# A change to a kernel

A Trainium2 kernel in raw Bass. Each change is traced through the code before it is run; then its result is given, and at the end why.

## The inputs

From the reference program:

~~~python
kernel_name = 'mk_cond_seq_d4_seqx_r4_a32db9'
~~~

The reference program's inputs, by name, type and shape:

~~~text
x: float32 [32, 64, 256]
itok_B_0_15: int32 [32]
itok_B_34_63: int32 [32]
fside_Bx16xSxS_0: float32 [32, 16, 64, 64]
condB_theta: float32 [32]
condB_phi: float32 [32]
itok_B_6_14: int32 [32]
mask_Bx1xSxS_bk0: bool [32, 1, 64, 64]
L0_cond_down_W: float32 [64, 256]
L0_cond_down_b: float32 [64]
L0_cond_up_W: float32 [256, 64]
L0_cond_up_b: float32 [256]
L0_cond_expert_W: float32 [16, 64, 64]
L0_cond_expert_b: float32 [16, 64]
L0_cond_domain_emb: float32 [16, 64]
L0_cond_ln_gamma: float32 [256]
L0_cond_ln_beta: float32 [256]
L1_cond_W_ada: float32 [256, 512]
L1_cond_b_ada: float32 [512]
L1_cond_Wq: float32 [256, 256]
L1_cond_bq: float32 [256]
L1_cond_Wk: float32 [256, 256]
L1_cond_bk: float32 [256]
L1_cond_Wv: float32 [256, 256]
L1_cond_bv: float32 [256]
L1_cond_Wo: float32 [256, 256]
L1_cond_bo: float32 [256]
L1_cond_W1: float32 [256, 1024]
L1_cond_b1: float32 [1024]
L1_cond_W2: float32 [1024, 256]
L1_cond_b2: float32 [256]
L1_cond_g2: float32 [256]
L1_cond_beta2: float32 [256]
L3_cond_ln_g: float32 [256]
L3_cond_ln_b: float32 [256]
L3_cond_subj_emb: float32 [32, 64]
L3_cond_hyp_w1: float32 [64, 128]
L3_cond_hyp_b1: float32 [128]
L3_cond_hyp_w2: float32 [128, 128]
L3_cond_hyp_b2: float32 [128]
L3_cond_sty_w1: float32 [128, 64]
L3_cond_sty_b1: float32 [64]
L3_cond_sty_w2: float32 [64, 512]
L3_cond_sty_b2: float32 [512]
L3_cond_router_w: float32 [256, 8]
L3_cond_exp_w1: float32 [8, 256, 1024]
L3_cond_exp_b1: float32 [8, 1024]
L3_cond_exp_w2: float32 [8, 1024, 256]
L3_cond_exp_b2: float32 [8, 256]
~~~

## The kernel

This version passes the check below. Parts that the changes do not touch are left out, as marked.

~~~python
from contextlib import ExitStack
import numpy as np
import concourse.bass as bass
import concourse.mybir as mybir
F32 = mybir.dt.float32
I32 = mybir.dt.int32
U8 = mybir.dt.uint8
U32 = mybir.dt.uint32
F16 = mybir.dt.float16
ALU = mybir.AluOpType
ACT = mybir.ActivationFunctionType
AX = mybir.AxisListType
P = 128
B, S, D = 32, 64, 256
N = B * S
# ... lines 16 to 21 left out
CT = 512
NCH = N // CT
# ... lines 24 to 26 left out
KD = D // P
# ... lines 28 to 54 left out
        self.sem, self.per, self.start = sem, per, start
    def of(self, c, n):
        return c * self.per + n + self.start
def build(nc, t, out):
    with ExitStack() as ctx:
# ... lines 60 to 63 left out
        def count(name, per):
            return Count(sem(name), per, 0)
        def free(name, per):
            return Count(sem(name), per, 1)
        bank = [ctx.enter_context(nc.psum_tensor(f"bank{i}", [P, 512], F32)) for i in range(8)]
# ... lines 69 to 80 left out
        wq, wk, wv = (w_qkv[:, :, i * D:(i + 1) * D] for i in range(3))
# ... lines 82 to 103 left out
        x1 = carve(P, KD, CT)
# ... lines 105 to 202 left out
        before = sb("before", [P, TT + 1, E])
# ... lines 204 to 254 left out
        up_done, y_ready = count("up_done", 2), free("y_ready", 2)
        xn1_ready, turn1_done = count("xn1_ready", 1), count("turn1_done", 2)
        ada_scaled, x1_ready = count("ada_scaled", 2), count("x1_ready", 2)
        q_done, q_ready = count("q_done", 2), count("q_ready", 2)
        k_done, k0_ready, k1_ready = count("k_done", 2), count("k0_ready", 1), count("k1_ready", 1)
# ... lines 260 to 262 left out
        biased = [free(f"biased{u}", 4) for u in range(2)]
# ... lines 264 to 271 left out
        ctx_ready = [count(f"ctx_ready{u}", 2) for u in range(2)]
        wo_done, x2_ready = free("wo_done", 2), count("x2_ready", 2)
        x2b_ready = count("x2b_ready", 1)
        xn2_ready, turn2_done, h_ready = count("xn2_ready", 1), count("turn2_done", 2), count("h_ready", 2)
        ff1_done, ff_ready = count("ff1_done", KF), count("ff_ready", KF)
        ff2_done, x3_ready = count("ff2_done", 2), count("x3_ready", 2)
        rot_step, odd_ready = count("rot_step", 2), count("odd_ready", 1)
        xn3_ready, turn3_done, h0_ready = count("xn3_ready", 1), count("turn3_done", 2), count("h0_ready", 2)
        style_ready, h3_ready = count("style_ready", 1), count("h3_ready", 1)
# ... lines 281 to 288 stand in the diff
        disp_ready, xs_out = count("disp_ready", 1), count("xs_out", 16 * 2 * TT)
        x_stored, rows_sent = free("x_stored", 16), free("rows_sent", 1)
        stage_in, split_hi, split_lo = count("stage_in", 64), count("split_hi", 4), free("split_lo", 4)
        w_out = free("w_out", 64)
        plan, plan_ready, rest_out = sem("plan"), sem("plan_ready"), sem("rest_out")
        weights_in = sem("weights_in")
        xs_in = [sem(f"xs_in{j}") for j in range(2)]
        turned, xs_f_ready = sem("turned"), sem("xs_f_ready")
        gate_step, gates_ready = sem("gate_step"), sem("gates_ready")
# ... lines 298 to 310 left out
            (w_qkv, t["w_qkv"].rearrange("(k p) n -> p k n", p=P)), (wo, t["wo"].rearrange("(k p) n -> p k n", p=P)),
            (biases, t["biases"].broadcast_to([P, 2, D])), (w1, t["w1"].rearrange("(k p) n -> p k n", p=P)),
            (w2, t["w2"].rearrange("(k p) n -> p k n", p=P)),
            (router, t["router"].rearrange("(k p) n -> p k n", p=P)), (moe_b2, t["moe_b2"]),
        ]
        N_EARLY, N_COND, N_MAIN = 16 * len(early), 16 * len(cond), 16 * len(main)
        block = ctx.enter_context(nc.Block())
        @block.sync
        def _(sp):
# ... lines 320 to 326 stand in the diff
                sp.wait_ge(dom_ready, 1)
                sp.wait_ge(w_step.sem, w_step.of(c, 0))
                _, chosen = nc.values_load_multi_w_load_instructions(
                    dom_at[0:1, bass.ds(c * CB, CB)], engines=[mybir.EngineType.SP], min_val=0, max_val=NDOM - 1)
                for b in range(CB):
                    sp.dma_start(w_raw[:, b, :], t["exp_w"][bass.ds(chosen[b], 1), :, :].rearrange("e a o -> a (e o)")
                                 ).then_inc(w_raw_in.sem, 16)
# ... lines 334 to 344 stand in the diff
                    sp.dma_start(stage[:].rearrange("p (k n) -> p k n", k=KD if q % 2 == 0 else KF),
                                 w_part[bass.ds(c * 2 + q // 2, 1), :, :].rearrange("e (k p) n -> p (e k) n", p=P)
                                 ).then_inc(stage_in.sem, 16)
                    sp.wait_ge(split_lo.sem, split_lo.of(c, q + 1))
# ... lines 349 to 354 stand in the diff
                    sp.dma_start(w_moe[:, bass.ds(e * WE, WE)], w_dram[bass.ds(e, 1), :, :].rearrange("e p n -> p (e n)")
                                 ).then_inc(weights_in, 16)
            sp.wait_ge(w_out.sem, w_out.of(NCH, 0))
            sp.wait_ge(ctx_ready[1].sem, ctx_ready[1].of(NCH, 0))
            sp.dma_start(w_moe[:, 0:WE], w_dram[0]).then_inc(weights_in, 16)
            load_weights(1, FIRST_HALF)
            sp.wait_ge(plan_ready, 1)
            _, rests = nc.values_load_multi_w_load_instructions(
                rest_i[0:1, :], engines=[mybir.EngineType.SP], min_val=0, max_val=E * CAP - P)
            for rest in rests:
                sp.dma_start(xs_dram[bass.ds(rest, P), :], empty[:]).then_inc(rest_out, 16)
            sp.dma_start(xs_dram[E * CAP:E * CAP + P, :], empty[:]).then_inc(rest_out, 16)
            sp.wait_ge(x_stored.sem, x_stored.of(NCH, 0))
            load_weights(FIRST_HALF, E)
            sp.wait_ge(weights_in, 16 * E)
        @block.gpsimd
        def _(pool):
            for free_at_first in (w_step, rows_sent):
                pool.sem_inc(free_at_first.sem, 1)
            def select(c):
                pool.wait_ge(expert_done.sem, expert_done.of(c, 0))
                pool.wait_ge(w_raw_in.sem, w_raw_in.of(c, 16 * CB))
                pool.tensor_tensor(w_sel[:], w_raw[:],
                                   valid[0:A, bass.ds(c * CB, CB)].unsqueeze(2).broadcast_to([A, CB, A]),
                                   ALU.mult).then_inc(w_step.sem, 1)
                pool.tensor_tensor(w_id[:], ident[0:A, 0:A].unsqueeze(1).broadcast_to([A, CB, A]),
                                   invalid[0:A, bass.ds(c * CB, CB)].unsqueeze(2).broadcast_to([A, CB, A]),
                                   ALU.mult).then_inc(w_step.sem, 1)
                pool.wait_ge(w_step.sem, w_step.of(c, 2))
                pool.tensor_tensor(w_sel[:], w_sel[:], w_id[:], ALU.add).then_inc(w_sel_ready.sem, 1)
# ... lines 385 to 392 left out
            def shift_norm(c):
                for k in range(KD):
                    pool.wait_ge(ada_scaled.sem, ada_scaled.of(c, k + 1))
                    if k == 0:
                        pool.wait_ge(wo_done.sem, wo_done.of(c, 0))
                    pool.tensor_tensor(
                        x1[:, k, :].rearrange("p (b s) -> p b s", s=S),
                        ada_t[:, k, :].rearrange("p (b s) -> p b s", s=S),
                        ada[:, KD + k, bass.ds(c * CB, CB)].unsqueeze(2).broadcast_to([P, CB, S]),
                        ALU.add).then_inc(x1_ready.sem, 1)
            def softmax(c):
                for u in range(2):
                    pool.wait_ge(max_ready[u].sem, max_ready[u].of(c, 1))
                    v = sc[u][:].rearrange("p r a h k -> p (r a h) k")
                    pool.tensor_tensor(v, v, sc_max[u][:].unsqueeze(2).broadcast_to([P, 32, S]),
                                       ALU.subtract).then_inc(shifted[u].sem, 1)
                for u in range(2):
                    pool.wait_ge(inv_ready[u].sem, inv_ready[u].of(c, 1))
                    v = sc[u][:].rearrange("p r a h k -> p (r a h) k")
                    pool.tensor_tensor(v, v, sc_inv[u][:].unsqueeze(2).broadcast_to([P, 32, S]),
                                       ALU.mult).then_inc(prob_ready[u].sem, 1)
            def residual(c):
                pool.wait_ge(xn2_ready.sem, xn2_ready.of(c, 1))
                pool.tensor_tensor(x2[:], x2[:], b2[:].unsqueeze(1).broadcast_to([P, TT, D]),
                                   ALU.add).then_inc(x2b_ready.sem, 1)
# ... lines 418 to 436 left out
                            out=xs_dram[:, :], out_offset=bass.IndirectOffsetOnAxis(ap=slot[:, a, i:i + 1], axis=0),
                            in_=disp[:, i, :], in_offset=None).then_inc(xs_out.sem, 16)
                pool.wait_ge(xs_out.sem, xs_out.of(c, 16 * 2 * TT))
                pool.sem_inc(rows_sent.sem, 1)
            pool.wait_ge(setup, SETUP_DOM)
            select(0)
            pool.wait_ge(cond_in, N_COND)
            pool.tensor_scalar(mask_add[:], mask_u8[:], MASKED, None, ALU.mult).then_inc(mask_ready, 1)
            pool.wait_ge(mask_ready, 1)
# ... lines 446 to 461 stand in the diff
            pool.wait_ge(x_stored.sem, x_stored.of(NCH, 0))
            def add_rows(n, j):
                pool.wait_ge(gates_ready, n + 1)
                pool.nop(nofuse=True)
                pool.tensor_copy(ids[j][:], meta[:, bass.ds(n, 1), 0].bitcast(U32)).then_inc(ids_ready, 1)
                pool.wait_ge(ids_ready, n + 1)
                pool.wait_ge(ys_ready, n + 3)
                pool.nop(nofuse=True)
# ... lines 470 to 477 left out
            with pool.Fori(0, TILES // 2) as i:
                for j in range(2):
                    add_rows(i * 2 + j, j)
            if TILES % 2:
                add_rows(TILES - 1, 0)
        @block.scalar
        def _(act):
            def hidden(c):
                act.wait_ge(down_done.sem, down_done.of(c, 1))
                act.activation(hid[:], bank[0][0:A, :], ACT.Gelu, bias=down_b[:, 0:1]).then_inc(hid_ready.sem, 1)
            def split_high(c, q):
# ... lines 489 to 499 stand in the diff
                               scale=parity[:, 1:2]).then_inc(k0_ready.sem, 1)
            def values(c):
                act.wait_ge(v_done.sem, v_done.of(c, 1))
                for s in range(2):
                    act.activation(v_bd[64 * s:64 * s + 64, 0:4, :, s, :].rearrange("p b j d -> p (b j) d"),
                                   bank[0][64 * s:64 * s + 64, :].rearrange("p (j d) -> p j d", d=HD),
                                   ACT.Copy).then_inc(v0_ready.sem, 1)
            def exponentials(c):
# ... lines 508 to 530 left out
            def norm3(c):
                for k in range(KD):
                    act.wait_ge(turn3_done.sem, turn3_done.of(c, k + 1))
                    act.activation(h0[:, k, :], bank[4 + k][:], ACT.Identity, bias=ln_b[:, k:k + 1],
                                   scale=ln_g[:, k:k + 1]).then_inc(h0_ready.sem, 1)
            def style(c):
                act.wait_ge(style_ready.sem, style_ready.of(c, 1))
                for k in range(KD):
                    for b in range(CB):
                        i = k * CB + b
                        ins = act.activation(h3[:, k, S * b:S * b + S], h0[:, k, S * b:S * b + S], ACT.Identity,
                                             bias=in_b[:, i:i + 1], scale=in_a[:, i:i + 1])
                ins.then_inc(h3_ready.sem, 1)
# ... lines 544 to 560 left out
            hidden(0)
            act.wait_ge(setup, SETUP_ANGLES)
            act.activation(sin_t[:], angle[:], ACT.Sin).then_inc(setup_act, 1)
            act.activation(cos_t[:], cos_in[:], ACT.Sin).then_inc(setup_act, 1)
            act.wait_ge(setup_act, 2)
            act.activation(emb[:, 0, :], sin_t[:, 0:B], ACT.Silu).then_inc(setup_act, 1)
            act.activation(emb[:, 1, :], cos_t[:, 0:B], ACT.Silu).then_inc(setup_act, 1)
            act.wait_ge(setup, SETUP_ABS)
            act.activation(soft[:, 1], soft[:, 0], ACT.Exp).then_inc(setup_act, 1)
            act.wait_ge(setup, SETUP_ABS + 1)
# ... lines 571 to 599 stand in the diff
            style(NCH - 1)
            rows(NCH - 1)
            store(NCH - 1)
            def values_of(table, n, count, most):
                _, values = nc.values_load_multi_w_load_instructions(
                    table[0:1, bass.ds(n, count)], engines=[mybir.EngineType.Activation], min_val=0, max_val=most)
                return values
            def load_rows(r, j, e):
                act.wait_ge(weights_in, e * 16 + 16)
                act.dma_start(xs[j][:], xs_dram[bass.ds(r, P), :]).then_inc(xs_in[j], 16)
            def hidden(n, j, e, g):
                act.wait_ge(m1_done, n * 2 + g + 1)
                act.nop(nofuse=True)
                for f in range(4 * g, 4 * g + 4):
                    ins = act.activation(h32[j][:, f, :], bank[2 * j + g][:, P * (f % 4):P * (f % 4) + P], ACT.Relu,
                                         bias=moe_b1[:, bass.ds(e, 1), f], scale=1.0 / W_SCALE)
                ins.then_inc(h32_ready, 1)
# ... lines 617 to 626 left out
            act.wait_ge(rows_sent.sem, rows_sent.of(NCH, 0))
# ... lines 628 to 635 left out
            for n in range(2):
                rows_after(n, n, row_at[n + 2], expert[n + 2])
                hidden(n, n, expert[n], 0)
                hidden(n, n, expert[n], 1)
            with act.Fori(0, TURNS) as i:
                row_at = values_of(tile_ri, i * STEPS + 4, STEPS, E * CAP)
                expert = values_of(tile_ei, i * STEPS + 2, STEPS + 2, E - 1)
                for j in range(STEPS):
                    rows_after(i * STEPS + j + 2, j % 2, row_at[j], expert[j + 2])
                    hidden(i * STEPS + j + 2, j % 2, expert[j], 0)
                    scaled(i * STEPS + j, j % 2)
                    hidden(i * STEPS + j + 2, j % 2, expert[j], 1)
            row_at = values_of(tile_ri, LEFT + 2, TILES - LEFT, E * CAP)
            expert = values_of(tile_ei, LEFT, TILES - LEFT + 2, E - 1)
            for n in range(LEFT, TILES):
                rows_after(n, n % 2, row_at[n - LEFT], expert[n - LEFT + 2])
                hidden(n, n % 2, expert[n - LEFT], 0)
                scaled(n - 2, n % 2)
                hidden(n, n % 2, expert[n - LEFT], 1)
# ... lines 655 to 659 left out
        def _(dve):
            for free_at_first in (y_ready, acc_ready, rows_ready, split_lo, biased[0], biased[1]):
                dve.sem_inc(free_at_first.sem, 1)
            done = [0]
            def step(ins):
                done[0] += 1
                ins.then_inc(setup, 1)
                dve.wait_ge(setup, done[0])
# ... lines 668 to 685 left out
            assert done[0] == SETUP_DOM
            dve.wait_ge(zeroed, 7)
            def split_low(c, q):
                dve.wait_ge(split_hi.sem, split_hi.of(c, q + 1))
                dve.scalar_tensor_tensor(split[:, 1, :], stage[:], W_SCALE, split[:, 0, :], ALU.mult,
                                         ALU.subtract).then_inc(split_lo.sem, 1)
            def stepper(step, c):
                n = [0]
                def vec(ins):
                    n[0] += 1
                    ins.then_inc(step.sem, 1)
                    dve.wait_ge(step.sem, step.of(c, n[0]))
                def finish():
                    assert n[0] == step.per, (n, step.per)
                return vec, finish
# ... lines 701 to 710 left out
                    ins = dve.bn_stats(stats[:, i, :], z[:, i, :])
                vec(ins)
                dve.nop(nofuse=True)
                for i in range(TT):
                    ins = dve.bn_aggr(mv[:, i, :], stats[:, i, :])
                vec(ins)
                rsqrt(vec, TT, 1e-5)
            def normalise(dst, z):
                for i in range(TT):
# ... lines 720 to 739 stand in the diff
                        ins = dve.scalar_tensor_tensor(y[:, i, :], y[:, i, :], mv[:, i, 0:1], gamma0[:],
                                                       ALU.subtract, ALU.mult)
                    vec(ins)
                    for i in range(TT):
                        ins = dve.scalar_tensor_tensor(y[:, i, :], y[:, i, :], rstd[:, i:i + 1], beta0[:],
                                                       ALU.mult, ALU.add)
# ... lines 746 to 751 stand in the diff
                        dve.tensor_tensor(ada_t[:, k, :].rearrange("p (b s) -> p b s", s=S),
                                          bank[k][:].rearrange("p (b s) -> p b s", s=S),
                                          ada[:, k, bass.ds(c * CB, CB)].unsqueeze(2).broadcast_to([P, CB, S]),
                                          ALU.mult).then_inc(ada_scaled.sem, 1)
                def keys():
                    dve.wait_ge(k_done.sem, k_done.of(c, 2))
                    dve.tensor_scalar(k_f[:, 1, 0, :], bank[3][:], bk[:, 1:2], parity[:, 0:1], ALU.add, ALU.mult)
                    dve.tensor_scalar(k_f[:, 1, 1, :], bank[3][:], bk[:, 1:2], parity[:, 1:2], ALU.add,
                                      ALU.mult).then_inc(k1_ready.sem, 1)
                def values():
                    dve.wait_ge(v_done.sem, v_done.of(c, 2))
                    for s in range(2):
                        dve.tensor_copy(v_bd[64 * s:64 * s + 64, 4:8, :, s, :].rearrange("p b j d -> p (b j) d"),
                                        bank[1][64 * s:64 * s + 64, :].rearrange("p (j d) -> p j d", d=HD)
                                        ).then_inc(v1_ready.sem, 1)
                def scores(u):
                    for i, r in enumerate(BANK_ORDER):
                        dve.wait_ge(score_done[u].sem, score_done[u].of(c, i + 1))
                        dve.wait_ge(bias_masked[u].sem, bias_masked[u].of(c, i + 1))
                        v = sc[u][:, r].rearrange("p a h k -> p (a h k)")
                        dve.tensor_tensor(v, bank[r][:], v, ALU.add).then_inc(biased[u].sem, 1)
                    dve.wait_ge(biased[u].sem, biased[u].of(c, 4))
                    dve.tensor_reduce(sc_max[u][:], sc[u][:].rearrange("p r a h k -> p (r a h) k"), AX.X,
                                      ALU.max).then_inc(max_ready[u].sem, 1)
                def sums(u):
                    dve.wait_ge(exp_ready[u].sem, exp_ready[u].of(c, 1))
                    vec(dve.tensor_reduce(sc_sum[u][:], sc[u][:].rearrange("p r a h k -> p (r a h) k"), AX.X, ALU.add))
# ... lines 779 to 785 stand in the diff
                    for g in range(2):
# ... lines 787 to 792 stand in the diff
                    normalise(xn2, x2).then_inc(xn2_ready.sem, 1)
                def rotate():
                    dve.wait_ge(x2b_ready.sem, x2b_ready.of(c, 1))
                    for g in range(2):
                        dve.wait_ge(ff2_done.sem, ff2_done.of(c, g + 1))
                        dve.tensor_tensor(x3[:, 2 * g:2 * g + 2, :], bank[6 + g][:].rearrange("p (n d) -> p n d", d=D),
                                          x2[:, 2 * g:2 * g + 2, :], ALU.add).then_inc(x3_ready.sem, 1)
                    v3 = x3[:].rearrange("p n (i a e) -> p n i a e", a=2, e=2)
                    v4 = x4[:].rearrange("p n (i a e) -> p n i a e", a=2, e=2)
                    cs = cos_t[:, bass.ds(B + c * TT * 2, TT * 2)].rearrange("p (n a) -> p n a", a=2)
                    sn = sin_t[:, bass.ds(B + c * TT * 2, TT * 2)].rearrange("p (n a) -> p n a", a=2)
                    cs = cs.unsqueeze(2).broadcast_to([P, TT, S, 2])
                    sn = sn.unsqueeze(2).broadcast_to([P, TT, S, 2])
                    dve.wait_ge(x3_ready.sem, x3_ready.of(c, 2))
# ... lines 807 to 812 stand in the diff
                def style():
                    dve.wait_ge(h0_ready.sem, h0_ready.of(c, 2))
                    for k in range(KD):
                        for b in range(CB):
                            ins = dve.bn_stats(stats[:, k * CB + b, :], h0[:, k, S * b:S * b + S])
                    vec(ins)
                    dve.nop(nofuse=True)
                    for i in range(KD * CB):
                        ins = dve.bn_aggr(mv[:, i, :], stats[:, i, :])
# ... lines 822 to 834 left out
                def largest(top, hot, values, first):
                    vec(dve.tensor_reduce(top[:], values[:], AX.X, ALU.max))
                    vec(dve.tensor_tensor(cand[:], values[:], wide(top), ALU.is_equal))
# ... lines 838 to 840 left out
                def choose():
# ... lines 842 to 848 left out
                def find_place():
# ... lines 850 to 863 left out
                def fill_rows():
# ... lines 865 to 879 left out
                    dve.tensor_tensor(hot1[:], hot1[:], wide(gate1), ALU.mult)
                    vec(dve.tensor_tensor(hot2[:], hot2[:], wide(gate2), ALU.mult))
                    dve.tensor_tensor(gate[:], hot1[:], hot2[:], ALU.add).then_inc(gate_ready.sem, 1)
                def accumulate():
                    dve.wait_ge(gate_turned.sem, gate_turned.of(c, 1))
                    dve.tensor_copy(gate_f[:], bank[7][0:E, :]).then_inc(gate_f_ready.sem, 1)
                    for g in range(2):
                        dve.wait_ge(b2_done.sem, b2_done.of(c, g + 1))
                        dve.tensor_tensor(x4b[:, 2 * g:2 * g + 2, :],
# ... lines 889 to 896 stand in the diff
            step(dve.tensor_tensor(q_lo[:], q_hi[:], quot[:], ALU.subtract))
            step(dve.tensor_tensor(q_hi[:], q_hi[:], q_lo[:], ALU.subtract))
            step(dve.tensor_tensor(q_lo[:], quot[:], q_hi[:], ALU.subtract))
            step(dve.scalar_tensor_tensor(time_f[:], q_hi[:], -100.0, time_f[:], ALU.mult, ALU.add))
            step(dve.scalar_tensor_tensor(time_f[:], q_lo[:], -100.0, time_f[:], ALU.mult, ALU.add))
            step(dve.scalar_tensor_tensor(time_f[:], time_f[:], 0.01, quot[:], ALU.mult, ALU.add))
            step(dve.tensor_scalar(angle[:, 0:B], time_f[:], 4000.0, freqs[:, 0:1], ALU.mult, ALU.mult))
            step(dve.tensor_scalar(turns[:], angle[:], INV_2PI, ROUND, ALU.mult, ALU.add))
            step(dve.tensor_scalar(turns[:], turns[:], ROUND, None, ALU.subtract))
# ... lines 906 to 911 left out
            assert done[0] == SETUP_ANGLES
# ... lines 913 to 916 left out
            assert done[0] == SETUP_SUB
# ... lines 918 to 921 left out
            assert done[0] == SETUP_SE
# ... lines 923 to 932 left out
            assert done[0] == SETUP_ABS
            dve.wait_ge(setup_act, 5)
            step(dve.tensor_scalar(soft[:, 2], soft[:, 1], 1.0, None, ALU.add))
            step(dve.tensor_scalar(gamma3[:], soft[:, 2], -1.0, None, ALU.add))
            step(dve.tensor_tensor(gamma3[:], soft[:, 1], gamma3[:], ALU.subtract))
            step(dve.scalar_tensor_tensor(gamma3[:], sty[:, 0:KD, :], 0.0, gamma3[:], ALU.max, ALU.add))
            dve.wait_ge(setup_act, 6)
            step(dve.tensor_tensor(gamma3[:], gamma3[:], soft[:, 3], ALU.add))
            step(dve.tensor_scalar(gamma3[:], gamma3[:], 1e-8, None, ALU.add))
            dve.wait_ge(setup_pe, 7)
            for m in range(2 * KD):
                step(dve.tensor_scalar(ada[:, m, :], bank[5][:, B * m:B * m + B], b_ada[:, m:m + 1],
# ... lines 945 to 950 stand in the diff
            split_low(0, 0)
            keys()
            values()
# ... lines 954 to 986 stand in the diff
            planned = [0]
            def plan_step(ins):
                planned[0] += 1
                ins.then_inc(plan, 1)
                dve.wait_ge(plan, planned[0])
            plan_step(dve.tensor_tensor(over[:], seen[:].unsqueeze(2).broadcast_to([P, E, NT]),
                                        tile_m[:].unsqueeze(1).broadcast_to([P, E, NT]), ALU.is_gt))
            plan_step(dve.tensor_reduce(n_tiles[:], over[:], AX.X, ALU.add))
# ... lines 995 to 1018 left out
            accumulate()
            dve.wait_ge(acc_ready.sem, acc_ready.of(NCH, 0))
            dve.wait_ge(w_out.sem, w_out.of(NCH, 0))
# ... lines 1022 to 1044 left out
            with dve.Fori(0, TURNS) as i:
# ... lines 1046 to 1052 left out
        def _(pe):
            for free_at_first in (down_done, expert_done, wo_done, prob_turned[0], prob_turned[1]):
                pe.sem_inc(free_at_first.sem, 1)
            pe.wait_ge(early_in, N_EARLY)
            pe.wait_ge(setup, SETUP_DOM - 1)
            pe.matmul(bank[7][0:A, 0:B], dom_emb[:], hot_dom[:], start=True, stop=False)
            pe.matmul(bank[7][0:A, 0:B], exp_b[:], hot_val[:], start=False, stop=True).then_inc(setup_pe, 1)
            def turn(z, k, first_bank, done):
                for i in range(TT):
                    mm = pe.transpose(bank[first_bank + k][:, P * i:P * i + P], z[:, i, P * k:P * k + P], ident[:])
# ... lines 1063 to 1068 stand in the diff
            def domain_experts(c):
                pe.wait_ge(hid_ready.sem, hid_ready.of(c, 1))
                pe.wait_ge(w_sel_ready.sem, w_sel_ready.of(c, 1))
                pe.nop(nofuse=True)
                for b in range(CB):
                    mm = pe.matmul(bank[1][0:A, S * b:S * b + S], w_sel[:, b, :], hid[:, S * b:S * b + S],
                                   start=True, stop=True)
                mm.then_inc(expert_done.sem, 1)
            def up_projection(c):
                pe.wait_ge(hid2_ready.sem, hid2_ready.of(c, 1))
                for i in range(TT):
                    mm = pe.matmul(bank[2 + i // 2][:, D * (i % 2):D * (i % 2) + D], hid2[:, P * i:P * i + P], up_w[:],
                                   start=True, stop=True)
                    if i % 2:
                        mm.then_inc(up_done.sem, 1)
            def turn1(c):
# ... lines 1085 to 1098 stand in the diff
                    for s in range(2):
                        for k in range(KD):
                            mm = pe.matmul(bank[b // 4][64 * s:64 * s + 64, P * (b % 4):P * (b % 4) + P],
                                           x1[:, k, S * b:S * b + S], wv[:, k, P * s:P * s + P],
                                           start=(k == 0), stop=(k == KD - 1))
                    if b % 4 == 3:
                        mm.then_inc(v_done.sem, 1)
            def scores(c, u):
                if u == 0:
                    pe.wait_ge(k0_ready.sem, k0_ready.of(c, 1))
                    pe.wait_ge(k1_ready.sem, k1_ready.of(c, 1))
                for i, r in enumerate(BANK_ORDER):
                    if u == 1:
                        pe.wait_ge(biased[0].sem, biased[0].of(c, i + 1))
# ... lines 1113 to 1125 left out
            def context(c, u):
                pe.wait_ge(prob_ready[u].sem, prob_ready[u].of(c, 1))
                if u == 0:
                    pe.wait_ge(biased[1].sem, biased[1].of(c, 4))
# ... lines 1130 to 1149 left out
            def output_projection(c):
# ... lines 1151 to 1153 left out
                for g in range(2):
                    for i in range(2):
# ... lines 1156 to 1159 left out
                        for k in range(KD):
                            mm = pe.matmul(bank[6 + g][:, D * i + P * k:D * i + P * k + P], x1[:, k, at:at + P], ident[:],
# ... lines 1162 to 1187 left out
            def turn3(c):
                pe.wait_ge(xn3_ready.sem, xn3_ready.of(c, 1))
                for k in range(KD):
                    turn(xn3, k, 4, turn3_done)
# ... lines 1192 to 1215 left out
            def expert_biases(c):
                pe.wait_ge(gate_f_ready.sem, gate_f_ready.of(c, 1))
                for i in range(TT):
                    mm = pe.matmul(bank[6 + i // 2][:, D * (i % 2):D * (i % 2) + D], gate_f[:, P * i:P * i + P], moe_b2[:],
                                   start=True, stop=True)
                    if i % 2:
                        mm.then_inc(b2_done.sem, 1)
            down_projection(0)
# ... lines 1224 to 1236 left out
            pe.wait_ge(setup_act, 4)
            for m in range(2 * KD):
                for k in range(KD):
                    mm = pe.matmul(bank[5][:, B * m:B * m + B], w_ada[:, k, P * m:P * m + P], emb[:, k, :],
                                   start=(k == 0), stop=(k == KD - 1))
            mm.then_inc(setup_pe, 1)
            domain_experts(0)
            pe.wait_ge(zeroed, 7)
            up_projection(0)
# ... lines 1246 to 1277 stand in the diff
            pe.wait_ge(acc_ready.sem, acc_ready.of(NCH, 0))
            pe.wait_ge(plan_ready, 1)
            def turn_rows(n, j, turn):
                pe.wait_ge(xs_in[j], turn * 16 + 16)
                for k in range(4):
                    mm = pe.transpose(bank[6 + j][:, 64 * k:64 * k + 64].bitcast(F16),
                                      xs[j][:, 64 * k:64 * k + 64].bitcast(F16), ident16[:])
                mm.then_inc(turned, 1)
            def expert_of(n):
# ... lines 1287 to 1327 left out
            with pe.Fori(0, TURNS) as i:
# ... lines 1329 to 1409 left out
~~~

## The check

Each version is built for the chip and then run in the instruction-level simulator with its race detector on. The run must end, and the outputs must be finite and agree with the reference within bounds. A version can fail by a data race, a semaphore race, a deadlock, NaN or inf, wrong values, a read of memory that it has not written, or a refusal by the build. The simulator fills memory that was never written with NaN and refuses most reads of bytes that still belong to an earlier tile.

## Change 1, to the kernel above

~~~diff
--- before.py
+++ after.py
@@ -281,8 +281,8 @@
         logit_done, gap_ready, gap_exp = count("logit_done", 1), count("gap_ready", 1), count("gap_exp", 1)
         gate_ready, gate_turned, gate_f_ready = count("gate_ready", 1), count("gate_turned", 1), count("gate_f_ready", 1)
         b2_done, acc_ready = count("b2_done", 2), free("acc_ready", 2)
-        FIRST_STEPS, SECOND_STEPS = 30, 71
-        first_step, second_step = count("first_step", FIRST_STEPS), count("second_step", SECOND_STEPS)
+        adapter_step, attention_step = count("adapter_step", 28), count("attention_step", 2)
+        second_step = count("second_step", 71)
         picks_ready, rank_done = count("picks_ready", 1), count("rank_done", 1)
         slot_ready = count("slot_ready", 1)
         rows_done, rows_hi, rows_ready = count("rows_done", 2), count("rows_hi", 2), free("rows_ready", 2)
@@ -320,7 +320,7 @@
             sp.sem_inc(w_out.sem, 1)
             for dst, src in early:
                 sp.dma_start(dst[:], src).then_inc(early_in, 16)
-            with sp.Fori(0, NCH) as c:
+            def load_x(c):
                 sp.wait_ge(down_done.sem, down_done.of(c, 0))
                 sp.dma_start(x_f[:], t["x_f"].rearrange("(k p) n -> p k n", p=P)[:, :, bass.ds(c * CT, CT)]
                              ).then_inc(x_f_in.sem, 16)
@@ -334,11 +334,13 @@
                 sp.wait_ge(y_ready.sem, y_ready.of(c, 0))
                 sp.dma_start(x_t[:], t["x_t"].rearrange("(n p) d -> p n d", p=P)[:, bass.ds(c * TT, TT), :]
                              ).then_inc(x_t_in.sem, 16)
+            def load_bias(c):
                 for u in range(2):
                     sp.wait_ge(prob_turned[u].sem, prob_turned[u].of(c, 0))
                     sp.dma_start(sc[u][:].rearrange("p r a h k -> p (r a h k)"),
                                  t["bias"][bass.ds(c * 2 + u, 1), :, :].rearrange("s p n -> (s p) n")
                                  ).then_inc(bias_in[u].sem, 16)
+            def pass_weights(c):
                 for q in range(4):
                     sp.wait_ge(split_lo.sem, split_lo.of(c, q))
                     w_part = t["moe_w1"] if q % 2 == 0 else t["moe_w2"]
@@ -349,6 +351,16 @@
                     sp.dma_start(w_dram[bass.ds(c * 2 + q // 2, 1), :, q % 2 * (WE // 2):(q % 2 + 1) * (WE // 2)]
                                  .rearrange("e p n -> p (e n)"), split[:].rearrange("p h n -> p (h n)")
                                  ).then_inc(w_out.sem, 16)
+            load_x(0)
+            load_bias(0)
+            load_x(1)
+            pass_weights(0)
+            with sp.Fori(0, NCH - 2) as c:
+                load_bias(c + 1)
+                load_x(c + 2)
+                pass_weights(c + 1)
+            load_bias(NCH - 1)
+            pass_weights(NCH - 1)
             def load_weights(first, last):
                 with sp.Fori(first, last) as e:
                     sp.wait_ge(weights_in, e * 16)
@@ -446,16 +458,21 @@
             mask(0)
             pool.wait_ge(cond_ready, 1)
             shift_norm(0)
+            select(1)
+            softmax(0)
             pool.wait_ge(main_in, N_MAIN)
-            softmax(0)
-            with pool.Fori(0, NCH - 1) as c:
-                select(c + 1)
+            def beside(c, adapter):
+                shift_norm(c + 1)
                 mask(c + 1)
                 residual(c)
-                shift_norm(c + 1)
+                if adapter:
+                    select(c + 2)
                 rotate_odd(c)
                 softmax(c + 1)
                 dispatch(c)
+            with pool.Fori(0, NCH - 2) as c:
+                beside(c, True)
+            beside(NCH - 2, False)
             residual(NCH - 1)
             rotate_odd(NCH - 1)
             dispatch(NCH - 1)
@@ -489,11 +506,12 @@
                 act.wait_ge(stage_in.sem, stage_in.of(c, 16 * (q + 1)))
                 act.wait_ge(w_out.sem, w_out.of(c, 16 * q))
                 act.activation(split[:, 0, :], stage[:], ACT.Copy, scale=W_SCALE).then_inc(split_hi.sem, 1)
-            def queries_keys(c):
+            def queries(c):
                 for m in range(KD):
                     act.wait_ge(q_done.sem, q_done.of(c, m + 1))
                     act.activation(q_f[:, m, :], bank[m][:], ACT.Identity, bias=bq4[:, m:m + 1],
                                    scale=0.25).then_inc(q_ready.sem, 1)
+            def keys(c):
                 act.wait_ge(k_done.sem, k_done.of(c, 1))
                 act.activation(k_f[:, 0, 0, :], bank[2][:], ACT.Identity, bias=bkp[:, 0:1], scale=parity[:, 0:1])
                 act.activation(k_f[:, 0, 1, :], bank[2][:], ACT.Identity, bias=bkp[:, 1:2],
@@ -571,29 +589,36 @@
             act.activation(soft[:, 3], soft[:, 2], ACT.Ln).then_inc(setup_act, 1)
             act.wait_ge(main_in, N_MAIN)
             split_high(0, 0)
-            queries_keys(0)
+            queries(0)
+            keys(0)
             values(0)
             split_high(0, 1)
             exponentials(0)
+            hidden(1)
             split_high(0, 2)
             context(0)
             split_high(0, 3)
-            with act.Fori(0, NCH - 1) as c:
-                hidden(c + 1)
-                split_high(c + 1, 0)
+            def beside(c, adapter):
+                queries(c + 1)
                 feed_forward_in(c)
                 feed_forward(c)
+                split_high(c + 1, 0)
+                keys(c + 1)
                 split_high(c + 1, 1)
-                queries_keys(c + 1)
+                values(c + 1)
                 norm3(c)
-                values(c + 1)
+                style(c)
                 split_high(c + 1, 2)
-                style(c)
-                split_high(c + 1, 3)
                 exponentials(c + 1)
                 rows(c)
+                if adapter:
+                    hidden(c + 2)
                 context(c + 1)
                 store(c)
+                split_high(c + 1, 3)
+            with act.Fori(0, NCH - 2) as c:
+                beside(c, True)
+            beside(NCH - 2, False)
             feed_forward_in(NCH - 1)
             feed_forward(NCH - 1)
             norm3(NCH - 1)
@@ -720,20 +745,21 @@
                     ins = dve.tensor_scalar(dst[:, i, :], z[:, i, :], mv[:, i, 0:1], rstd[:, i:i + 1],
                                             ALU.subtract, ALU.mult)
                 return ins
-            def first_half(c):
-                vec, finish = stepper(first_step, c)
+            def adapter(c):
+                vec, finish = stepper(adapter_step, c)
                 def hidden():
                     dve.wait_ge(expert_done.sem, expert_done.of(c, 1))
                     dve.tensor_tensor(hid2[0:A, :].rearrange("p (b s) -> p b s", s=S),
                                       bank[1][0:A, :].rearrange("p (b s) -> p b s", s=S),
                                       add_o[:, bass.ds(c * CB, CB)].unsqueeze(2).broadcast_to([A, CB, S]),
                                       ALU.add).then_inc(hid2_ready.sem, 1)
-                def norms():
+                def residual():
                     dve.wait_ge(x_t_in.sem, x_t_in.of(c, 16))
                     for g in range(2):
                         dve.wait_ge(up_done.sem, up_done.of(c, g + 1))
                         dve.tensor_tensor(y[:, 2 * g:2 * g + 2, :], bank[2 + g][:].rearrange("p (n d) -> p n d", d=D),
                                           x_t[:, 2 * g:2 * g + 2, :], ALU.add).then_inc(y_ready.sem, 1)
+                def norms():
                     dve.wait_ge(y_ready.sem, y_ready.of(c, 2))
                     token_stats(vec, y)
                     for i in range(TT):
@@ -746,6 +772,10 @@
                     vec(ins)
                     token_stats(vec, y)
                     normalise(xn1, y).then_inc(xn1_ready.sem, 1)
+                    finish()
+                return hidden, residual, norms
+            def attention(c):
+                vec, finish = stepper(attention_step, c)
                 def scale_norm():
                     for k in range(KD):
                         dve.wait_ge(turn1_done.sem, turn1_done.of(c, k + 1))
@@ -779,7 +809,7 @@
                     dve.reciprocal(sc_inv[u][:], sc_sum[u][:]).then_inc(inv_ready[u].sem, 1)
                     if u == 1:
                         finish()
-                return hidden, norms, scale_norm, keys, values, scores, sums
+                return scale_norm, keys, values, scores, sums
             def second_half(c):
                 vec, finish = stepper(second_step, c)
                 def residual():
@@ -787,6 +817,7 @@
                         dve.wait_ge(wo_done.sem, wo_done.of(c, g + 1))
                         dve.tensor_tensor(x2[:, 2 * g:2 * g + 2, :], bank[6 + g][:].rearrange("p (n d) -> p n d", d=D),
                                           bo[:].unsqueeze(1).broadcast_to([P, 2, D]), ALU.add).then_inc(x2_ready.sem, 1)
+                def norm2():
                     dve.wait_ge(x2_ready.sem, x2_ready.of(c, 2))
                     token_stats(vec, x2)
                     dve.wait_ge(x_stored.sem, x_stored.of(c, 0))
@@ -807,6 +838,7 @@
                     dve.tensor_tensor(rot[0], v3[:, :, :, :, 0], cs, ALU.mult)
                     vec(dve.tensor_tensor(rot[1], v3[:, :, :, :, 1], sn, ALU.mult))
                     vec(dve.tensor_tensor(v4[:, :, :, :, 0], rot[0], rot[1], ALU.add))
+                def norm3():
                     dve.wait_ge(odd_ready.sem, odd_ready.of(c, 1))
                     token_stats(vec, x4)
                     normalise(xn3, x4).then_inc(xn3_ready.sem, 1)
@@ -889,8 +921,9 @@
                                           bank[6 + g][:].rearrange("p (n d) -> p n d", d=D),
                                           x4[:, 2 * g:2 * g + 2, :], ALU.add).then_inc(acc_ready.sem, 1)
                     finish()
-                return residual, rotate, style, choose, find_place, fill_rows, accumulate
-            hidden, norms, scale_norm, keys, values, scores, sums = first_half(0)
+                return residual, norm2, rotate, norm3, style, choose, find_place, fill_rows, accumulate
+            hidden, residual, norms = adapter(0)
+            scale_norm, keys, values, scores, sums = attention(0)
             step(dve.tensor_copy(time_f[:], time_i[:]))
             step(dve.tensor_scalar(quot[:], time_f[:], 0.01, None, ALU.mult))
             step(dve.tensor_scalar(q_hi[:], quot[:], 4097.0, None, ALU.mult))
@@ -945,6 +978,7 @@
                                        1.0 if m < KD else 0.0, ALU.add, ALU.add))
             dve.drain().then_inc(cond_ready, 1)
             hidden()
+            residual()
             norms()
             scale_norm()
             dve.wait_ge(main_in, N_MAIN)
@@ -954,33 +988,47 @@
             scores(0)
             split_low(0, 1)
             scores(1)
+            hidden, residual, norms = adapter(1)
+            hidden()
             sums(0)
+            residual()
             sums(1)
             split_low(0, 2)
+            norms()
             split_low(0, 3)
-            with dve.Fori(0, NCH - 1) as c:
-                hidden, norms, scale_norm, keys, values, scores, sums = first_half(c + 1)
-                residual, rotate, style, choose, find_place, fill_rows, accumulate = second_half(c)
+            def beside(c, with_adapter):
+                scale_norm, keys, values, scores, sums = attention(c + 1)
+                residual, norm2, rotate, norm3, style, choose, find_place, fill_rows, accumulate = second_half(c)
                 residual()
-                hidden()
+                scale_norm()
+                norm2()
                 split_low(c + 1, 0)
-                norms()
-                scale_norm()
+                keys()
                 split_low(c + 1, 1)
                 rotate()
-                keys()
+                values()
+                norm3()
+                scores(0)
                 style()
-                values()
-                scores(0)
                 split_low(c + 1, 2)
                 scores(1)
-                split_low(c + 1, 3)
                 choose()
+                if with_adapter:
+                    hidden, adapter_residual, norms = adapter(c + 2)
+                    hidden()
                 sums(0)
                 find_place()
+                if with_adapter:
+                    adapter_residual()
                 sums(1)
                 fill_rows()
                 accumulate()
+                if with_adapter:
+                    norms()
+                split_low(c + 1, 3)
+            with dve.Fori(0, NCH - 2) as c:
+                beside(c, True)
+            beside(NCH - 2, False)
             *before_plan, accumulate = second_half(NCH - 1)
             for run_stage in before_plan:
                 run_stage()
@@ -1063,6 +1111,7 @@
                 mm.then_inc(done.sem, 1)
             def down_projection(c):
                 pe.wait_ge(x_f_in.sem, x_f_in.of(c, 16))
+                pe.wait_ge(biased[1].sem, biased[1].of(c, 0))
                 for k in range(KD):
                     mm = pe.matmul(bank[0][0:A, :], down_w[:, k, :], x_f[:, k, :], start=(k == 0), stop=(k == KD - 1))
                 mm.then_inc(down_done.sem, 1)
@@ -1085,14 +1134,17 @@
                 pe.wait_ge(xn1_ready.sem, xn1_ready.of(c, 1))
                 for k in range(KD):
                     turn(xn1, k, 0, turn1_done)
-            def queries_keys(c):
+            def project(c, first_bank, w, done):
+                for m in range(KD):
+                    for k in range(KD):
+                        mm = pe.matmul(bank[first_bank + m][:], w[:, k, P * m:P * m + P], x1[:, k, :],
+                                       start=(k == 0), stop=(k == KD - 1))
+                    mm.then_inc(done.sem, 1)
+            def queries(c):
                 pe.wait_ge(x1_ready.sem, x1_ready.of(c, 2))
-                for base, w, done in ((0, wq, q_done), (2, wk, k_done)):
-                    for m in range(KD):
-                        for k in range(KD):
-                            mm = pe.matmul(bank[base + m][:], w[:, k, P * m:P * m + P], x1[:, k, :],
-                                           start=(k == 0), stop=(k == KD - 1))
-                        mm.then_inc(done.sem, 1)
+                project(c, 0, wq, q_done)
+            def keys(c):
+                project(c, 2, wk, k_done)
             def values(c):
                 pe.wait_ge(q_ready.sem, q_ready.of(c, 2))
                 for b in range(CB):
@@ -1246,32 +1298,44 @@
             turn1(0)
             pe.wait_ge(cond_ready, 1)
             pe.wait_ge(main_in, N_MAIN)
-            queries_keys(0)
+            queries(0)
+            keys(0)
             values(0)
             scores(0, 0)
             scores(0, 1)
+            down_projection(1)
+            domain_experts(1)
+            up_projection(1)
+            pe.wait_ge(y_ready.sem, y_ready.of(1, 2))
             context(0, 0)
             context(0, 1)
-            with pe.Fori(0, NCH - 1) as c:
+            def beside(c, adapter):
                 output_projection(c)
-                down_projection(c + 1)
-                domain_experts(c + 1)
+                turn1(c + 1)
+                queries(c + 1)
                 turn2(c)
-                up_projection(c + 1)
                 feed_forward1(c)
-                turn1(c + 1)
+                keys(c + 1)
                 feed_forward2(c)
-                queries_keys(c + 1)
-                turn3(c)
                 values(c + 1)
                 scores(c + 1, 0)
+                turn3(c)
+                scores(c + 1, 1)
                 route(c)
-                scores(c + 1, 1)
+                if adapter:
+                    down_projection(c + 2)
                 rank(c)
+                if adapter:
+                    domain_experts(c + 2)
+                    up_projection(c + 2)
+                    pe.wait_ge(y_ready.sem, y_ready.of(c + 2, 2))
                 context(c + 1, 0)
                 turn_gates(c)
+                expert_biases(c)
                 context(c + 1, 1)
-                expert_biases(c)
+            with pe.Fori(0, NCH - 2) as c:
+                beside(c, True)
+            beside(NCH - 2, False)
             for run_stage in (output_projection, turn2, feed_forward1, feed_forward2, turn3, route, rank, turn_gates,
                               expert_biases):
                 run_stage(NCH - 1)
~~~

### Trace

1. The hunks, in the diff's order.
- Semaphores: `first_step` (30) becomes `adapter_step` (28) and `attention_step` (2).
- SP: the loop body is split into `load_x`, `load_bias` and `pass_weights`, and x runs a chunk ahead.
- Pool: `select` moves a chunk ahead, and `shift_norm(c + 1)` goes first.
- ACT: queries and keys are split, `hidden` runs a chunk ahead, and `split_high(.., 3)` is last.
- DVE: `first_half` becomes `adapter` and `attention`; `second_half` returns 9 stages.
- PE: `down_projection` gains a `biased[1]` wait. Adapter matmuls (banks 0 to 3) go before `context`, followed by a `y_ready` wait. `expert_biases` goes before `context(c + 1, 1)`.

2. Coverage of chunks. NCH = 2048/512 = 4.
- `Fori(0, 2)` gives c = 0, 1, then `beside(2, False)`.
- Adapter chunks: 0 and 1 in the prologue, then 2 and 3. Attention: 0, then 1, 2, 3. `second_half`: 0, 1, 2 and the tail's 3.
- SP: `load_x` 0, 1, 2, 3; `load_bias` 0, then 1, 2, then 3; `pass_weights` the same. Pool `select` and ACT `hidden`: 0, 1, 2, 3.
- Each counter sees its chunks once, in order.

3. Step counts. `sums` has one `vec` per u, so attention has 2. `adapter` takes all remaining `vec` calls of the old 30, hence 28. `finish()` stands at the end of `norms` and of `sums(1)`. The splits in `second_half` add no `vec`, so 71 holds. `*before_plan, accumulate` takes 8 + 1 of the 9 names.

4. Does `down_projection(1)` overwrite bank 0 before the scores are read?
- `biased[1]` has per 4 and start 1, so `of(1, 0)` = 5: the initial 1 plus four adds of chunk 0.
- DVE does the u = 0 adds before the u = 1 adds, so banks 0 to 3 have been read.
- For chunk 0 the value is 1, given by `dve.sem_inc`. For c + 2 = 3 it is 13, reached after chunk 2's scores.

5. Banks from the adapter to `context`.
- Bank 0 is read by ACT `hidden` before `hid_ready`, which `domain_experts` awaits.
- Bank 1 is read by DVE before `hid2_ready`, which `up_projection` awaits.
- Banks 2 and 3 are read by the residual. `pe.wait_ge(y_ready.sem, y_ready.of(c + 2, 2))` closes those before `context`.

6. `turn1(c + 1)` writes banks 0 and 1 right after `output_projection(c)`. The former order put `down_projection` (bank 0) and `domain_experts` (bank 1) there. The waits inside `output_projection` are left out. `queries` reuses 0 and 1 only after `x1_ready`, which follows `ada_scaled`, the read of both. `keys` writes 2 and 3, whose last adapter reads are behind `y_ready`. It lost its own `x1_ready` wait, but `queries(c)` precedes it on the same queue.

7. SBUF reuse.
- `x_t`, `x_f`: `load_x(c + 2)` waits `y_ready.of(c + 2, 0)` and `down_done.of(c + 2, 0)`, the last reads of chunk c + 1.
- `w_raw`: `w_step.of(c + 2, 0)` covers both products of chunk c + 1. `w_sel`: `expert_done.of(c + 2, 0)`.
- `hid`: ACT waits `down_done(c + 2)`, a later PE matmul than `domain_experts(c + 1)`; the Trainium skill says matmuls complete in program order. `hid2`: `expert_done(c + 2)` likewise follows `up_projection(c + 1)`.
- `xn1`: `norms(c + 2)` follows `scale_norm(c + 1)`, which waited `turn1_done` for both k.
- `x1`: `wo_done.of(c + 1, 0)` precedes the Pool write.
- `y`: the residual of c + 2 follows the reads of chunk c + 1 on the same DVE queue, with many waited steps between.

8. Prologue, is there a cycle?
- SP `load_x(1)` needs `residual(0)`, `select(0)` and `down_projection(0)`, all early.
- Pool `select(1)` then runs, and `softmax(0)` gives `shifted`. ACT `exponentials(0)`, whose body is left out, signals `exp_ready`, and `hidden(1)` follows.
- PE `domain_experts(1)` leads to DVE `hidden()`, then `sums(0)`, `residual()` and `y_ready` = 5. PE enters `context(0, 0)`. `sums(1)` gives `inv_ready[1]` for `context(0, 1)`.
- SP `pass_weights(0)` needs DVE `split_low(0, 3)` after `norms(1)`, and ACT `split_high(0, 3)` after `context(0)`. Neither needs `load_bias(1)`.

9. Middle trip, c = 1.
- PE `output_projection(1)`, then `turn1(2)`; DVE `scale_norm(2)` precedes `norm2(1)`; Pool starts with `shift_norm(2)`; ACT starts with `queries(2)`. These agree.
- PE `turn2(1)` gets `xn2` from `norm2`. ACT does the feed-forward, then `split_high(2, 0)`, which DVE's `split_low(2, 0)` awaits before `keys`.
- Stage data come after SP's `load_x(3)`, whose waits (`y_ready.of(3, 0)` = 7, `down_done` of chunk 2) were met in trip 0.
- Pool `select(3)` before `rotate_odd(1)` needs the same load and `expert_done.of(3, 0)` = 4, met in trip 0, so `odd_ready` and `norm3` proceed.
- PE `turn3(1)` after `scores(2, 0)` needs `xn3_ready`, which DVE gives before its own `scores(0)`. ACT `values(2)` is before `norm3(1)`.

10. Late part of a trip. DVE `choose` precedes `hidden`, so `rank(c)` can run, then `domain_experts(c + 2)`. That needs ACT `hidden(c + 2)`, which stands behind `rows(c)`. Would `rows(c)` await something DVE gives after `choose`? The bodies of `rows`, `find_place` and `fill_rows` are left out; the printed lines show no such wait.

11. `expert_biases(c)` before `context(c + 1, 1)` needs `gate_f_ready(c)`. DVE reaches `accumulate` after `sums(1)` and `fill_rows`. `sums(1)` waits `exp_ready[1]`, from ACT before its `context`. Neither needs PE's second context. Banks 6 and 7 are then read by `accumulate`; whether `context` uses them is in left-out lines.

12. Last trip, `beside(2, False)`. No chunk 4 is touched. SP ends with `load_bias(3)` and `pass_weights(3)`; ACT and DVE end with their split 3, giving `w_out` its total before `w_moe` is loaded. The later ACT `def hidden(n, j, e, g)` rebinds the name only after all `beside` calls have been traced.

13. Weighing. No printed line shows a fault. The riskiest new access is the adapter matmuls into banks 0 to 3 between the scores and `context`. It is closed by `biased[1].of(c, 0)` at the front and `y_ready.of(c + 2, 2)` at the back. What remains is the hidden bodies: a `rows` cycle, banks of `context`, `route` and `rank`, and overlaps made by `carve`. The forecast is a pass; a deadlock or a race through left-out lines is the chief alternative.

Verdict before the run: it passes the check (chance of passing: 77 in 100).

### Result

The version passed the check.

## Why change 1 passed

A near version deadlocked:

~~~text
DeadlockException: Deadlock detected!
simulate(): machine quiescent with 19 timeline(s) still parked — deadlock:
  core 0 I-1126: parked on SemWait { wait: SyncWait { sync_type: semaphore, id: 143, ant_name: Some("shifted0"), wait_mode: sem_ge_imm, wait_value: Some(1), wait_reg: None }, receive_overhead_ns: 8 }
  core 0 I-192: parked on SemWait { wait: SyncWait { sync_type: semaphore, id: 199, ant_name: Some("split_lo"), wait_mode: sem_ge_imm, wait_value: Some(4), wait_reg: None }, receive_overhead_ns: 0 }
[cut]
~~~

From that version to this one:

~~~diff
--- before.py
+++ after.py
@@ -354,6 +354,6 @@
             load_x(0)
             load_bias(0)
+            load_x(1)
             pass_weights(0)
-            load_x(1)
             with sp.Fori(0, NCH - 2) as c:
                 load_bias(c + 1)
~~~

The change moves the adapter of chunk 1 into the prologue, so `load_x(1)` becomes a precondition of finishing chunk 0's work in the prologue. Pool runs `select(1)` before `softmax(0)`, and `select(1)` waits `w_raw_in.of(c, 16 * CB)`, data that `load_x(1)` brings. DVE runs `hidden()` of `adapter(1)` before `split_low(0, 2)`, and that needs `expert_done` of chunk 1, hence `x_f` from `load_x(1)` too.

The line that keeps this right is `load_x(1)` placed before `pass_weights(0)`. Apart from the setup wait on `dom_ready`, its own waits ask only for early chunk 0 work: `down_projection(0)`, `select(0)` and `residual(0)`.

The near version had the two calls reversed. `pass_weights(0)` needs `split_lo` at 4: the initial 1 plus three `split_low` steps. The third stands behind work that needs `load_x(1)`, which stood behind `pass_weights(0)`, a cycle.

The message fits. I-192, likely SP, is parked on `split_lo` at 4. I-1126, likely ACT in `exponentials(0)`, is parked on `shifted0` at 1, which Pool gives only after `select(1)`. ACT therefore never reaches `split_high(0, 2)` either.

The deciding rule comes from the code and its in-order engine programs: a load must not stand behind a wait whose increment needs that load. The message confirms it.

On a chip. No chip run of this version is shown, and a pass in the simulator leaves that open.

The trace in hindsight. The forecast was right. Step 8 decided it: it placed `load_x(1)` after early work only and put `split_low(0, 3)` after `norms(1)`. It cleared `pass_weights(0)` of needing `load_bias(1)` but never said that it needs `load_x(1)`, so the closing line was only half named; step 13 chose the bank 0 to 3 accesses as riskiest instead.

Steps 6, 8, 10 and 11 rested partly on left-out bodies. The pass settles, for the simulator, the doubts about `rows`, the banks of `context`, and the waits in `output_projection`.

To carry over. When a stage of the next chunk is moved ahead of the current chunk's remaining work, check on the loading queue that its load is issued before any wait whose increment now stands behind that stage, the prologue included.
